# A change to a kernel

A Trainium2 kernel in Tile for eight cores. Each change is traced through the code before it is run; then its result is given, and at the end why.

## The inputs

From the reference program:

~~~python
kernel_name = 'mk_conv_seq_d1_conv_nchw256_124839'
_drawn_inputs = setup_float32
def setup_float32(seed: int = 0):
    np.random.seed(seed)
    _w = jnp.asarray
    def _rec_inputs():
        import jax
        import jax.numpy as jnp
        _gk = jax.random.key(0)
        x = 7.22e-05 + 1 * jax.random.normal(jax.random.fold_in(_gk, 1), (32, 256, 32, 32), jnp.float32)
        return x
    x = _rec_inputs()
    def _L0_conv_setup():
        import jax, jax.numpy as jnp
        import numpy as np
        EPS = 1e-05
        GROUPS = 8
        def group_norm(x, w, b):
            B, C, H, W = x.shape
            xg = x.reshape(B, GROUPS, C // GROUPS, H, W)
            mu = xg.mean(axis=(2, 3, 4), keepdims=True)
            var = xg.var(axis=(2, 3, 4), keepdims=True)
            xn = ((xg - mu) * jax.lax.rsqrt(var + EPS)).reshape(B, C, H, W)
            return xn * w[None, :, None, None] + b[None, :, None, None]
        key = jax.random.key(0)
        ks = jax.random.split(key, 6)
        B, C, H, W = (32, 256, 32, 32)
        x = jax.random.normal(ks[0], (B, C, H, W), dtype=jnp.float32)
        norm_w = jnp.ones((C,), dtype=jnp.float32)
        norm_b = jnp.zeros((C,), dtype=jnp.float32)
        qkv_w = jax.random.normal(ks[1], (3 * C, C), dtype=jnp.float32) * C ** (-0.5)
        proj_w = jax.random.normal(ks[2], (C, C), dtype=jnp.float32) * C ** (-0.5)
        proj_b = jnp.zeros((C,), dtype=jnp.float32)
        return {'x': x, 'norm_w': norm_w, 'norm_b': norm_b, 'qkv_w': qkv_w, 'proj_w': proj_w, 'proj_b': proj_b}
    _L0_conv_all = _L0_conv_setup()
    _L0_conv_in = {k: v for k, v in _L0_conv_all.items() if k in ('norm_w', 'norm_b', 'qkv_w', 'proj_w', 'proj_b', )}
    del _L0_conv_all
    return {
        "x": x,
        "L0_conv_norm_w": _L0_conv_in["norm_w"],
        "L0_conv_norm_b": _L0_conv_in["norm_b"],
        "L0_conv_qkv_w": _L0_conv_in["qkv_w"],
        "L0_conv_proj_w": _L0_conv_in["proj_w"],
        "L0_conv_proj_b": _L0_conv_in["proj_b"],
    }
def setup_float32(seed=0):
    import zlib
    import numpy as np
    out = dict(_drawn_inputs(seed))
    spreads = {'L0_conv_norm_w': (1.0, 0.2), 'L0_conv_norm_b': (0.0, 0.1), 'L0_conv_proj_b': (0.0, 0.1)}
    factors = {}
    for name, (base, spread) in spreads.items():
        noise = np.random.default_rng([zlib.crc32(name.encode()), seed]).standard_normal(out[name].shape)
        drawn = base * np.exp(spread * noise) if base else spread * noise
        out[name] = jnp.asarray(drawn.astype(out[name].dtype))
    for name, factor in factors.items():
        out[name] = (out[name] * factor).astype(out[name].dtype)
    return out
def setup_inputs():
    return {k: jnp.asarray(v).astype(jnp.bfloat16) for k, v in setup_float32(0).items()}
~~~

## The kernel

This version passes the check below.

~~~python
import concourse.bass as bass
import concourse.tile as tile
from concourse import mybir
from concourse.kernels.custom_comms.operand import get_peer_info
from concourse.kernels.custom_comms.mesh import tile_mesh_allgather_device
from concourse.libnrt import ArmIdentity
BF16 = mybir.dt.bfloat16
F32 = mybir.dt.float32
I32 = mybir.dt.int32
ALU = mybir.AluOpType
ACT = mybir.ActivationFunctionType
ENG = mybir.EngineType
AX = mybir.AxisListType
NCORES = 8
C = 256
N = 1024
NIMG = 4
NH = 2
HN = N // NH
CT = 2
MT = N // 128
NS = MT // 2
EPS = 1e-5
SPLIT = (4, 5, 6, 7, 8, 9)
Z_HI = 2.0 ** 60
Z_LO = 2.0 ** -60
def input_shard_spec():
    return {"x": (("core_a", "core_b", "hbm"), None, None, None)}
def _phys_of_logical():
    return {ArmIdentity(k, n=128).logical: ArmIdentity(k, n=128).pa for k in range(128)}
def kernel(tc, ins, outs):
    nc = tc.nc
    x, out = ins["x"], outs[0]
    xv = x.rearrange("b (t p) h w -> b p t (h w)", p=128)
    xd = x.rearrange("b (t p) h w -> b t p (h w)", p=128)
    ov = out.rearrange("b (t p) h w -> b p t (h w)", p=128)
    orv = out.rearrange("(r i) (t p) h w -> i t p r (h w)", p=128, i=NIMG)
    phys = _phys_of_logical()
    blocks = [(i, h, 0, HN) for i in range(NIMG - 1) for h in range(NH)]
    blocks += [(NIMG - 1, h, q0, HN // 2) for h in range(NH) for q0 in (0, HN // 2)]
    NB = len(blocks)
    chunks = [(b, 0, CT) for b in range(NB) if b not in SPLIT]
    chunks += [(b, c2, 1) for b in SPLIT for c2 in range(CT)]
    chunks.sort()
    chunk_of = {(b, c0 + cn - 1): k for k, (b, c0, cn) in enumerate(chunks)}
    with (
        tc.sbuf_pool(name="const", bufs=1) as const,
        tc.sbuf_pool(name="xs", bufs=NIMG) as xs,
        tc.sbuf_pool(name="work", bufs=2) as work,
        tc.sbuf_pool(name="small", bufs=2) as small,
        tc.psum_pool(name="ps_s", bufs=2) as ps_s,
        tc.psum_pool(name="ps_o", bufs=2) as ps_o,
        tc.psum_pool(name="ps_g", bufs=2) as ps_g,
    ):
        recv = const.tile([128, NCORES - 1, NIMG, NH, CT, HN], BF16, name="recv")
        every = const.tile([128, NCORES, 1], F32, name="every")
        bad = const.tile([128, 1], F32, name="bad")
        with (
            tc.collective(
                replica_groups=[list(range(NCORES))], shared_outs=[recv[:], every[:]],
                sems=len(chunks) + 2
            ) as cc,
            tc.manual_schedule(engines={ENG.PE, ENG.DVE, ENG.Activation, ENG.SP, ENG.Pool}),
        ):
            xt = [xs.tile([128, NH, CT, HN], BF16, name="xt") for _ in range(NIMG)]
            wqkv = const.tile([128, 6, C], BF16, name="wqkv")
            wqkv_v = ins["L0_conv_qkv_w"].rearrange("(t p) c -> p t c", p=128)
            wp = const.tile([128, CT, C], BF16, name="wp")
            vecs = const.tile([128, 3, CT], BF16, name="vecs")
            def load_x(eng, i, h):
                eng.dma_start(out=xt[i][:, h], in_=xv[i][:, :, h * HN:(h + 1) * HN])
            nc.scalar.preload_act_table_set("natural_log_exp_and_others")
            for h in range(NH):
                for ct in range(CT):
                    nc.sync.dma_start(out=xt[0][:, h, ct], in_=xv[0][:, ct, h * HN:(h + 1) * HN])
            nc.sync.dma_start(out=wqkv[:, 0:4, :], in_=wqkv_v[:, 0:4, :])
            for k, nm in enumerate(("L0_conv_norm_w", "L0_conv_norm_b", "L0_conv_proj_b")):
                nc.sync.dma_start(
                    out=vecs[:, k, :], in_=ins[nm].rearrange("(t p) -> p t", p=128))
            nc.sync.dma_start(
                out=wp[:], in_=ins["L0_conv_proj_w"].rearrange("(t p) c -> p t c", p=128))
            nc.sync.dma_start(out=wqkv[:, 4:6, :], in_=wqkv_v[:, 4:6, :])
            for i in range(1, NIMG):
                for h in range(NH):
                    load_x(nc.sync, i, h)
            ones = const.tile([128, 512], BF16, name="ones")
            nc.vector.memset(ones[:], 1.0)
            ident = const.tile([128, 128], BF16, name="ident")
            nc.gpsimd.memset(ident[:], 0.0)
            nc.gpsimd.affine_select(
                out=ident[:], in_=ident[:], compare_op=ALU.not_equal, fill=1.0, base=0,
                pattern=[[-1, 128]], channel_multiplier=1)
            gmat = const.tile([128, 128], F32, name="gmat")
            nc.vector.memset(gmat[:], 0.0)
            for g in range(4):
                nc.vector.memset(gmat[32 * g:32 * g + 32, 32 * g:32 * g + 32], 1.0 / 64.0)
            mhalf = const.tile([128, CT], F32, name="mhalf")
            nc.vector.memset(mhalf[:], -0.5)
            zlim = const.tile([128, 2], F32, name="zlim")
            nc.gpsimd.memset(zlim[:, 0:1], -Z_HI)
            nc.gpsimd.memset(zlim[:, 1:2], Z_LO)
            eps = const.tile([128, 1], F32, name="eps")
            nc.gpsimd.memset(eps[:], EPS)
            vecf = const.tile([128, 3, CT], F32, name="vecf")
            def warm(k):
                ps = ps_s.tile([128, 2, HN], F32, name="s")
                for _ in range(k):
                    nc.tensor.matmul(ps[:, 0, :], ones[:, :128], ones[:], start=True, stop=True)
            hs, gs, vs, norms = {}, {}, {}, {}
            def norm_stats(i, h, cts=range(CT)):
                if i not in norms:
                    norms[i] = {"st": small.tile([128, NH, CT, 6], F32, name="st"),
                                "mv": small.tile([128, NH, CT, 2], F32, name="mv")}
                for ct in cts:
                    nc.vector.bn_stats(norms[i]["st"][:, h, ct, :], xt[i][:, h, ct, :])
            def norm_stats_act(i, h, ct):
                mv = norms[i]["mv"]
                junk = small.tile([128, HN], BF16, name="junk")
                nc.scalar.activation(junk[:], xt[i][:, h, ct, :], ACT.Square, scale=HN ** -0.5,
                                     accum_out=mv[:, h, ct, 1:2])
                nc.scalar.activation(junk[:], xt[i][:, h, ct, :], ACT.Identity, scale=1.0 / HN,
                                     accum_out=mv[:, h, ct, 0:1])
            def norm_aggr(h, ct):
                nc.vector.bn_aggr(norms[0]["mv"][:, h, ct], norms[0]["st"][:, h, ct])
            def norm_second(h, ct):
                mv = norms[0]["mv"][:, h, ct]
                nc.vector.scalar_tensor_tensor(mv[:, 1:2], mv[:, 0:1], mv[:, 0:1], mv[:, 1:2],
                                               ALU.mult, ALU.add)
            def norm_pre(i, eng):
                st = norms[i]["st"][:].rearrange("p h t s -> p (h t) s")
                mv = norms[i]["mv"][:].rearrange("p h t s -> p (h t) s")
                for k in range(NH * CT):
                    nc.vector.bn_aggr(mv[:, k, :], st[:, k])
                sq = small.tile([128, NH * CT], F32, name="sq")
                eng.tensor_tensor(sq[:], mv[:, :, 0], mv[:, :, 0], ALU.mult)
                eng.tensor_tensor(mv[:, :, 1], mv[:, :, 1], sq[:], ALU.add)
                mv = norms[i]["mv"]
                eng.tensor_tensor(mv[:, 0], mv[:, 0], mv[:, 1], ALU.add)
            def norm_mm(i, halves=1):
                ps = ps_g.tile([128, CT, 2], F32, name="ps")
                for h in range(halves):
                    nc.tensor.matmul(ps[:].rearrange("p t s -> p (t s)"), gmat[:],
                                     norms[i]["mv"][:, h].rearrange("p t s -> p (t s)"),
                                     start=h == 0, stop=h == halves - 1)
                norms[i]["ps"] = ps
            def norm_post(i, eng):
                gm = small.tile([128, CT, 2], F32, name="gm")
                nc.scalar.copy(gm[:], norms[i]["ps"][:])
                var = small.tile([128, CT], F32, name="var")
                eng.tensor_tensor(var[:], gm[:, :, 0], gm[:, :, 0], ALU.mult)
                eng.tensor_tensor(var[:], gm[:, :, 1], var[:], ALU.subtract)
                eng.tensor_scalar(var[:], var[:], 0.0, EPS, ALU.max, ALU.add)
                rstd = small.tile([128, CT], F32, name="rstd")
                nc.gpsimd.tensor_tensor(rstd[:], var[:], mhalf[:], ALU.pow)
                ab = small.tile([128, 2, CT], F32, name="ab")
                eng.tensor_tensor(ab[:, 0], rstd[:], vecf[:, 0], ALU.mult)
                eng.tensor_tensor(ab[:, 1], gm[:, :, 0], ab[:, 0], ALU.mult)
                eng.tensor_tensor(ab[:, 1], vecf[:, 1], ab[:, 1], ALU.subtract)
                norms[i]["ab"] = ab
                hs[i] = work.tile([128, CT, N], BF16, name="h_sb")
            def norm_post_first():
                gp = norms[0]["ps"]
                var = small.tile([128, CT], F32, name="var")
                sq = small.tile([128, CT], F32, name="sqm")
                nc.scalar.activation(sq[:], gp[:, :, 0], ACT.Square)
                nc.vector.tensor_tensor(var[:], gp[:, :, 1], sq[:], ALU.subtract)
                nc.vector.tensor_scalar(var[:], var[:], 0.0, None, ALU.max)
                lnv = small.tile([128, CT], F32, name="lnv")
                nc.scalar.activation(lnv[:], var[:], ACT.Ln, bias=eps[:])
                rstd = small.tile([128, CT], F32, name="rstd")
                nc.scalar.activation(rstd[:], lnv[:], ACT.Exp, scale=-0.5)
                mw = small.tile([128, CT], F32, name="mw")
                nc.vector.scalar_tensor_tensor(mw[:], gp[:, :, 0], -1.0, vecf[:, 0], ALU.mult,
                                               ALU.mult)
                nc.vector.tensor_copy(msb[:].rearrange("p t c -> p (t c)"), mps[:])
                ab = small.tile([128, 2, CT], F32, name="ab")
                nc.vector.tensor_tensor(ab[:, 0], rstd[:], vecf[:, 0], ALU.mult)
                for ct in range(CT):
                    nc.vector.scalar_tensor_tensor(
                        ab[:, 1, ct:ct + 1], mw[:, ct:ct + 1], rstd[:, ct:ct + 1],
                        vecf[:, 1, ct:ct + 1], ALU.mult, ALU.add)
                norms[0]["ab"] = ab
                hs[0] = work.tile([128, CT, N], BF16, name="h_sb")
            def norm_apply(i, ct, halves, on_act=False):
                ab = norms[i]["ab"]
                h0, h1 = halves
                o = hs[i][:, ct, h0 * HN:h1 * HN].rearrange("p (h n) -> p h n", h=h1 - h0)
                if on_act:
                    nc.scalar.activation(o, xt[i][:, h0:h1, ct, :], ACT.Identity,
                                         scale=ab[:, 0, ct:ct + 1], bias=ab[:, 1, ct:ct + 1])
                else:
                    nc.vector.tensor_scalar(o, xt[i][:, h0:h1, ct, :], ab[:, 0, ct:ct + 1],
                                            ab[:, 1, ct:ct + 1], ALU.mult, ALU.add)
            def gproj(i, k, evac, spare=False):
                if k == 0:
                    gs[i] = work.tile([128, CT, N], BF16, name="g_sb")
                h, c2 = divmod(k, CT)
                ps = (ps_o.tile([128, 512], F32, name="po") if spare else
                      ps_g.tile([128, 512], F32, name="ps"))
                for ct in range(CT):
                    nc.tensor.matmul(ps[:], msb[:, ct, c2 * 128:(c2 + 1) * 128],
                                     hs[i][:, ct, h * HN:(h + 1) * HN],
                                     start=ct == 0, stop=ct == 1)
                evac(gs[i][:, c2, h * HN:(h + 1) * HN], ps[:])
            def vproj(i, k, evac):
                if k == 0:
                    vs[i] = work.tile([128, MT, C], BF16, name="v_sb")
                ps = ps_g.tile([128, 512], F32, name="ps")
                for q in range(2):
                    mt = 2 * k + q
                    for ct in range(CT):
                        nc.tensor.matmul(ps[:, q * C:(q + 1) * C],
                                         hs[i][:, ct, mt * 128:(mt + 1) * 128],
                                         wvp[:, ct, :], start=ct == 0, stop=ct == 1)
                evac(vs[i][:, 2 * k:2 * k + 2, :].rearrange("p m c -> p (m c)"), ps[:])
            pts, pss, rzs, pzs, pos = {}, {}, {}, {}, {}
            def cols(b):
                i, h, q0, w = blocks[b]
                return i, h, slice(q0, q0 + w), w, 1024 // w
            def wide(dt, k, w, size, name):
                t = work.tile([128, size], dt, name=name)
                return t[:, :k * w].rearrange("p (k w) -> p k w", w=w)
            def scores(b, j):
                i, h, qs, w, kt = cols(b)
                if j == 0:
                    pts[b] = wide(BF16, MT, w, MT * HN, "pt")
                pt = pts[b]
                ps = ps_s.tile([128, kt, w], F32, name="s")
                for k in range(kt):
                    mt = kt * j + k
                    for ct in range(CT):
                        nc.tensor.matmul(ps[:, k, :], hs[i][:, ct, mt * 128:(mt + 1) * 128],
                                         gs[i][:, ct, h * HN + qs.start:h * HN + qs.stop],
                                         start=ct == 0, stop=ct == 1)
                nc.scalar.activation(pt[:, kt * j:kt * (j + 1), :], ps[:], ACT.Exp,
                                     scale=C ** -0.5)
            def tree(b, kt, name="s1"):
                while kt > 1:
                    kt //= 2
                    w = cols(b)[3]
                    s1 = wide(BF16, kt, w, HN, name)
                    nc.vector.tensor_tensor(s1[:], pss[b][:, 0:kt], pss[b][:, kt:2 * kt], ALU.add)
                    pss[b] = s1
            def keysum(b, j):
                w, kt = cols(b)[3:]
                pt = pts[b]
                if kt == NS:
                    first = pss.get(b)
                    pss[b] = pt[:, kt * j:kt * (j + 1)]
                    tree(b, kt, "s0" if j == 0 else "s1")
                    if j == 1:
                        both = wide(BF16, 1, w, w, "s2")
                        nc.vector.tensor_tensor(both, first[:], pss[b][:], ALU.add)
                        pss[b] = both
                    return
                if j == 1:
                    pss[b] = wide(BF16, kt, w, N, "sm")
                    nc.vector.tensor_tensor(pss[b][:], pt[:, 0:kt], pt[:, kt:2 * kt], ALU.add)
                elif j > 1:
                    nc.vector.tensor_tensor(pss[b][:], pss[b][:], pt[:, kt * j:kt * (j + 1)],
                                            ALU.add)
                if kt * (j + 1) == MT:
                    tree(b, kt)
            zbad = const.tile([128, NB, 2], F32, name="zbad")
            def zcheck(b):
                pz = pzs[b]
                for k in range(2):
                    junk = small.tile([128, HN], BF16, name="zjunk")
                    nc.scalar.activation(junk[:, :pz.shape[-1]], pz[:], ACT.Relu,
                                         scale=1.0 - 2.0 * k, bias=zlim[:, k:k + 1],
                                         accum_out=zbad[:, b, k:k + 1])
            def zsum(b, more=(), check=True):
                w = cols(b)[3]
                pz = ps_g.tile([128, w], F32, name="ps")
                parts = [pss[b][:, 0], *more]
                for k, part in enumerate(parts):
                    nc.tensor.matmul(pz[:], ones[:, :128], part, start=k == 0,
                                     stop=k == len(parts) - 1)
                lz = wide(F32, 1, w, HN, "lz")[:, 0]
                nc.scalar.activation(lz, pz[:], ACT.Ln)
                rz = wide(F32, 1, w, HN, "rz")[:, 0]
                nc.scalar.activation(rz, lz, ACT.Exp, scale=-1.0)
                rzs[b] = rz
                pzs[b] = pz
                if check:
                    zcheck(b)
            def pv(b, c2, m0, m1):
                i, h, qs, w, kt = cols(b)
                if m0 == 0:
                    pos[b, c2] = ps_o.tile([128, w], F32, name="po")
                for mt in range(m0, m1):
                    nc.tensor.matmul(pos[b, c2][:], vs[i][:, mt, c2 * 128:(c2 + 1) * 128],
                                     pts[b][:, mt, :], start=mt == 0, stop=mt == MT - 1)
            def finish(b, c2, eng=nc.vector):
                i, h, qs, w, kt = cols(b)
                t = wide(F32, 1, w, HN, "t")[:, 0]
                nc.vector.tensor_tensor(t, pos[b, c2][:], rzs[b], ALU.mult)
                o = xt[i][:, h, c2, qs]
                if b < NB - 2:
                    eng.scalar_tensor_tensor(o, t, vecf[:, 2, c2:c2 + 1], o, ALU.add, ALU.add)
                else:
                    eng.tensor_tensor(o, t, xpb[:, c2, qs], ALU.add)
                if (b, c2) in chunk_of:
                    send(chunk_of[b, c2])
            def own_store(b, c2):
                i, h, qs, w, kt = cols(b)
                nc.scalar.dma_start(out=ov[i][:, c2, h * HN + qs.start:h * HN + qs.stop],
                                    in_=xt[i][:, h, c2, qs])
            sent = cc.sems[len(chunks) + 1]
            def sends_done():
                for arm in tc.SwitchCoreId([ENG.Pool], n=128):
                    rank = arm.logical % NCORES
                    if rank != 0:
                        p = get_peer_info(arm.pa, phys[arm.logical - rank])
                        cc.wait_inc(sent, len(chunks) * bin(p.peer_dma_mask).count("1"),
                                    acquire_for_writing=[t[:] for t in xt], block_collective=True)
            def send(k):
                b, c0, cn = chunks[k]
                i, h, qs, w, kt = cols(b)
                cs = slice(c0, c0 + cn)
                for arm in tc.SwitchCoreId([ENG.Pool, ENG.SP], n=128):
                    rank = arm.logical % NCORES
                    dst = phys[arm.logical - rank]
                    if rank != 0:
                        p = get_peer_info(arm.pa, dst)
                        cc.remote_dma(
                            recv[:, rank - 1, i, h, cs, qs], xt[i][:, h, cs, qs], remote_sem=cc.sems[k],
                            local_sem=sent, pid=p.peer_pid, routing_id=p.peer_routing_id,
                            dma_engine_mask=p.peer_dma_mask)
                    else:
                        inc = sum(
                            bin(get_peer_info(phys[arm.logical + r], dst).peer_dma_mask).count("1")
                            for r in range(1, NCORES))
                        if k == 0:
                            cc.wait_entry_barrier(synchronizes=[])
                        ohs = slice(h * HN + qs.start, h * HN + qs.stop)
                        if b < NB - 2:
                            nc.sync.dma_start(out=ov[i][:, cs, ohs], in_=xt[i][:, h, cs, qs])
                        cc.wait_inc(cc.sems[k], inc, acquire=[recv[:, :, i, h, cs, qs]])
                        for c2 in range(c0, c0 + cn):
                            nc.sync.dma_start(out=orv[i, c2][:, 1:, ohs],
                                              in_=recv[:, :, i, h, c2, qs])
            act_evac = nc.scalar.copy
            dve_evac = nc.vector.tensor_copy
            warm(9)
            norm_stats(0, 0, (0,))
            norm_stats_act(0, 0, 1)
            norm_aggr(0, 0)
            norm_stats(0, 1, (0,))
            norm_second(0, 0)
            norm_stats(0, 1, (1,))
            norm_aggr(1, 0)
            norm_aggr(1, 1)
            norm_second(1, 0)
            norm_second(1, 1)
            norm_mm(0, NH)
            msb = const.tile([128, CT, C], BF16, name="msb")
            mps = ps_o.tile([128, 512], F32, name="po")
            for ct in range(CT):
                for ot in range(CT):
                    nc.tensor.matmul(mps[:, ct * C:(ct + 1) * C],
                                     wqkv[:, ot, ct * 128:(ct + 1) * 128],
                                     wqkv[:, 2 + ot, :], start=ot == 0, stop=ot == 1)
            nc.vector.tensor_copy(vecf[:], vecs[:])
            norm_post_first()
            wpt = const.tile([128, CT, C], BF16, name="wpt")
            pt_ = ps_g.tile([128, 1024], BF16, name="ps")
            for ot in range(CT):
                for c2 in range(CT):
                    nc.tensor.transpose(pt_[:, (2 * ot + c2) * 128:(2 * ot + c2 + 1) * 128],
                                        wp[:, c2, ot * 128:(ot + 1) * 128], ident[:])
            nc.scalar.copy(wpt[:].rearrange("p t c -> p (t c)"), pt_[:, :512])
            warm(5)
            norm_apply(0, 0, (0, 1))
            norm_apply(0, 1, (0, 1))
            norm_apply(0, 0, (1, 2), on_act=True)
            norm_apply(0, 1, (1, 2))
            for k in range(2):
                gproj(0, k, act_evac if k % 2 else dve_evac)
            wvp = const.tile([128, CT, C], BF16, name="wvp")
            ps = ps_o.tile([128, 512], F32, name="po")
            for ct in range(CT):
                for ot in range(CT):
                    nc.tensor.matmul(ps[:, ct * C:(ct + 1) * C],
                                     wqkv[:, 4 + ot, ct * 128:(ct + 1) * 128],
                                     wpt[:, ot, :], start=ot == 0, stop=ot == 1)
            nc.scalar.copy(wvp[:].rearrange("p t c -> p (t c)"), ps[:])
            for k in range(2, 4):
                gproj(0, k, act_evac if k % 2 else dve_evac, spare=k > 2)
            xpb = const.tile([128, CT, HN], F32, name="xpb")
            for b in range(NB - 1):
                i, h, qs, w, kt = cols(b)
                ns = MT // kt
                nxt = i + 1
                first = h == 0 and qs.start == 0
                for j in range(ns):
                    scores(b, j)
                    if first and nxt < NIMG and j == (2 if b == 0 else 0):
                        norm_mm(nxt)
                        norm_post(nxt, nc.gpsimd)
                    s0, s1 = 4 * j // ns, 4 * (j + 1) // ns
                    for s in range(s0, s1):
                        if first:
                            vproj(i, s, act_evac)
                        elif nxt < NIMG:
                            for k in ((), (0,), (1,), (2, 3))[s] if b == 1 else (s,):
                                gproj(nxt, k, act_evac)
                        if b > 0:
                            c2, q = divmod(s, 2)
                            late = blocks[b - 1][3] < HN
                            if s == 1 and not late:
                                zsum(b - 1)
                            pv(b - 1, c2, q * 4, (q + 1) * 4)
                            if s == 1 and late:
                                zsum(b - 1)
                            if s == 1:
                                finish(b - 1, 0)
                    if first and nxt < NIMG:
                        if b == 0 and j < NH:
                            norm_stats(nxt, j)
                        if b == 0 and j == 1:
                            norm_pre(nxt, nc.gpsimd)
                        if j == 3 or b > 0 and j == 2:
                            for ct in range(CT) if b == 0 else (j - 2,):
                                norm_apply(nxt, ct, (0, NH))
                    elif not first and nxt + 1 < NIMG:
                        if j < NH:
                            norm_stats(nxt + 1, j)
                        elif j == NH:
                            norm_pre(nxt + 1, nc.gpsimd)
                    keysum(b, j)
                if b > 0:
                    finish(b - 1, 1)
                if b == 2:
                    for c2 in range(CT):
                        nc.gpsimd.tensor_scalar(xpb[:, c2], xt[NIMG - 1][:, NH - 1, c2],
                                                vecf[:, 2, c2:c2 + 1], None, ALU.add)
            a, b = NB - 2, NB - 1
            half = MT // 2
            scores(b, 0)
            pv(a, 0, 0, MT)
            zsum(a, check=False)
            keysum(b, 0)
            finish(a, 0)
            scores(b, 1)
            own_store(a, 0)
            zcheck(a)
            pv(a, 1, 0, MT)
            late = wide(BF16, half // 2, HN // 2, N, "sm")
            nc.vector.tensor_tensor(late, pts[b][:, half:half + half // 2],
                                    pts[b][:, half + half // 2:], ALU.add)
            finish(a, 1)
            pv(b, 0, 0, half)
            zsum(b, [late[:, m] for m in range(half // 2)], check=False)
            own_store(a, 1)
            pv(b, 0, half, MT)
            finish(b, 0)
            zcheck(b)
            own_store(b, 0)
            pv(b, 1, 0, MT)
            finish(b, 1)
            own_store(b, 1)
            nc.vector.tensor_reduce(bad[:], zbad[:], AX.XY, ALU.max)
            cc.remote_dma_broadcast_einops(
                every[:], bad[:], remote_sem=cc.sems[len(chunks)], repeat="R p f -> S p R f")
            sends_done()
            cc.wait_inc(cc.sems[len(chunks)], 16, acquire=[every[:]])
            flag = const.tile([128, 2], F32, name="flag")
            nc.vector.tensor_reduce(flag[:, 0:1], every[:], AX.XY, ALU.max)
            flagi = const.tile([128, 1], I32, name="flagi")
            nc.vector.tensor_scalar(flagi[:], flag[:, 0:1], 0.0, None, ALU.is_gt)
        redo = nc.values_load(flagi[0:1, 0:1], min_val=0, max_val=1,
                              skip_runtime_bounds_check_because="the result of a comparison")
        with tc.If(redo, preferred_fallthrough_block=False):
            flat = recv[:].rearrange("p a b c d e -> p (a b c d e)")
            n = NH * CT * HN
            with tc.For_i(0, NIMG) as img:
                i = 0
                norms.clear()
                xf = xs.tile([128, CT, N], BF16, name="xt")
                xt[i] = xf[:].rearrange("p c (h n) -> p h c n", h=NH)
                for ct in range(CT):
                    nc.gpsimd.dma_start(
                        out=xf[:, ct],
                        in_=xd[bass.ds(img, 1), ct].rearrange("b p n -> p (b n)"))
                for h in range(NH):
                    norm_stats(i, h)
                norm_pre(i, nc.vector)
                norm_mm(i)
                norm_post(i, nc.vector)
                for ct in range(CT):
                    norm_apply(i, ct, (0, NH))
                for k in range(4):
                    gproj(i, k, dve_evac)
                    vproj(i, k, act_evac)
                with tc.For_i(0, N, 128) as q0:
                    qs = bass.ds(q0, 128)
                    ps = ps_s.tile([128, 2, HN], F32, name="s")
                    for k in range(2):
                        for ct in range(CT):
                            nc.tensor.matmul(ps[:, k, :], gs[i][:, ct, qs],
                                             hs[i][:, ct, k * HN:(k + 1) * HN],
                                             start=ct == 0, stop=ct == 1)
                    mx = small.tile([128, 4], F32, name="mx")
                    nc.vector.tensor_reduce(mx[:, 0:1], ps[:], AX.XY, ALU.max)
                    nc.vector.tensor_scalar(mx[:, 1:2], mx[:, 0:1], -(C ** -0.5), None, ALU.mult)
                    p_sb = work.tile([128, N], BF16, name="sm")
                    nc.scalar.activation(p_sb[:], ps[:].rearrange("p k q -> p (k q)"), ACT.Exp,
                                         scale=C ** -0.5, bias=mx[:, 1:2], accum_out=mx[:, 2:3])
                    nc.vector.reciprocal(mx[:, 3:4], mx[:, 2:3])
                    nc.vector.tensor_scalar(p_sb[:], p_sb[:], mx[:, 3:4], None, ALU.mult)
                    pt_ = ps_g.tile([128, N], BF16, name="ps")
                    for mt in range(MT):
                        nc.tensor.transpose(pt_[:, mt * 128:(mt + 1) * 128],
                                            p_sb[:, mt * 128:(mt + 1) * 128], ident[:])
                    pt = wide(BF16, MT, 128, MT * HN, "pt")
                    nc.scalar.copy(pt.rearrange("p m q -> p (m q)"), pt_[:])
                    po = ps_o.tile([128, CT, 128], F32, name="po")
                    for c2 in range(CT):
                        for mt in range(MT):
                            nc.tensor.matmul(po[:, c2], vs[i][:, mt, c2 * 128:(c2 + 1) * 128],
                                             pt[:, mt, :], start=mt == 0, stop=mt == MT - 1)
                        nc.vector.scalar_tensor_tensor(
                            xf[:, c2, qs], po[:, c2], vecf[:, 2, c2:c2 + 1], xf[:, c2, qs],
                            ALU.add, ALU.add)
                nc.gpsimd.tensor_copy(flat[:, bass.ds(img * n, n)],
                                      xf[:].rearrange("p c n -> p (c n)"))
            for i in range(NIMG):
                a = NIMG * n + (i % 3) * NCORES * n
                got = flat[:, a:a + NCORES * n].rearrange("p (r f) -> p r f", r=NCORES)
                tile_mesh_allgather_device(
                    tc, got, flat[:, i * n:(i + 1) * n], "R p f -> S p R f",
                    replica_groups=[list(range(NCORES))])
                got = got.rearrange("p r (c n) -> p r c n", c=CT)
                for c2 in range(CT):
                    nc.gpsimd.dma_start(out=orv[i, c2], in_=got[:, :, c2])
~~~

## The check

Each version is built for the chip and then run in the instruction-level simulator with its race detector on. The run must end, and the outputs must be finite and agree with the reference within bounds. A version can fail by a data race, a semaphore race, a deadlock, NaN or inf, wrong values, a read of memory that it has not written, or a refusal by the build. The simulator fills memory that was never written with NaN and refuses most reads of bytes that still belong to an earlier tile. Tile gives a tile its slot at its first write; tiles of one tag take their slots in the order in which the code first writes them, while other ready work may be reordered; a deadlock over slots is found when the kernel is built.

## Change 1, to the kernel above

~~~diff
--- before.py
+++ after.py
@@ -1,6 +1,7 @@
 import concourse.bass as bass
 import concourse.tile as tile
 from concourse import mybir
+from concourse.bass_isa import ReduceOp
 from concourse.kernels.custom_comms.operand import get_peer_info
 from concourse.kernels.custom_comms.mesh import tile_mesh_allgather_device
 from concourse.libnrt import ArmIdentity
@@ -94,6 +95,10 @@
             nc.vector.memset(gmat[:], 0.0)
             for g in range(4):
                 nc.vector.memset(gmat[32 * g:32 * g + 32, 32 * g:32 * g + 32], 1.0 / 64.0)
+            gmask = const.tile([128, 4, 2 * CT], F32, name="gmask")
+            nc.vector.memset(gmask[:], 0.0)
+            for g in range(4):
+                nc.vector.memset(gmask[32 * g:32 * g + 32, g], 0.125)
             mhalf = const.tile([128, CT], F32, name="mhalf")
             nc.vector.memset(mhalf[:], -0.5)
             zlim = const.tile([128, 2], F32, name="zlim")
@@ -126,26 +131,37 @@
                 mv = norms[0]["mv"][:, h, ct]
                 nc.vector.scalar_tensor_tensor(mv[:, 1:2], mv[:, 0:1], mv[:, 0:1], mv[:, 1:2],
                                                ALU.mult, ALU.add)
-            def norm_pre(i, eng):
+            def norm_pre(i):
+                pool = nc.gpsimd
                 st = norms[i]["st"][:].rearrange("p h t s -> p (h t) s")
                 mv = norms[i]["mv"][:].rearrange("p h t s -> p (h t) s")
                 for k in range(NH * CT):
                     nc.vector.bn_aggr(mv[:, k, :], st[:, k])
                 sq = small.tile([128, NH * CT], F32, name="sq")
-                eng.tensor_tensor(sq[:], mv[:, :, 0], mv[:, :, 0], ALU.mult)
-                eng.tensor_tensor(mv[:, :, 1], mv[:, :, 1], sq[:], ALU.add)
+                pool.tensor_tensor(sq[:], mv[:, :, 0], mv[:, :, 0], ALU.mult)
+                pool.tensor_tensor(mv[:, :, 1], mv[:, :, 1], sq[:], ALU.add)
                 mv = norms[i]["mv"]
-                eng.tensor_tensor(mv[:, 0], mv[:, 0], mv[:, 1], ALU.add)
-            def norm_mm(i, halves=1):
+                pool.tensor_tensor(mv[:, 0], mv[:, 0], mv[:, 1], ALU.add)
+                each = mv[:, 0].rearrange("p t s -> p (t s)")
+                m4 = small.tile([128, 4, 2 * CT], F32, name="m4")
+                pool.tensor_tensor(m4[:], gmask[:],
+                                   each.unsqueeze(1).to_broadcast([128, 4, 2 * CT]), ALU.mult)
+                r4 = small.tile([128, 4, 2 * CT], F32, name="r4")
+                pool.partition_all_reduce(r4[:].rearrange("p g k -> p (g k)"),
+                                          m4[:].rearrange("p g k -> p (g k)"), 128, ReduceOp.add)
+                pool.tensor_tensor(r4[:], r4[:], gmask[:], ALU.mult)
+                pool.tensor_tensor(r4[:, 0:2], r4[:, 0:2], r4[:, 2:4], ALU.add)
+                pool.tensor_tensor(r4[:, 0], r4[:, 0], r4[:, 1], ALU.add)
+                norms[i]["gm"] = r4[:, 0].rearrange("p (t s) -> p t s", s=2)
+            def norm_mm(i):
                 ps = ps_g.tile([128, CT, 2], F32, name="ps")
-                for h in range(halves):
+                for h in range(NH):
                     nc.tensor.matmul(ps[:].rearrange("p t s -> p (t s)"), gmat[:],
                                      norms[i]["mv"][:, h].rearrange("p t s -> p (t s)"),
-                                     start=h == 0, stop=h == halves - 1)
+                                     start=h == 0, stop=h == NH - 1)
                 norms[i]["ps"] = ps
-            def norm_post(i, eng):
-                gm = small.tile([128, CT, 2], F32, name="gm")
-                nc.scalar.copy(gm[:], norms[i]["ps"][:])
+            def norm_post(i):
+                eng, gm = nc.gpsimd, norms[i]["gm"]
                 var = small.tile([128, CT], F32, name="var")
                 eng.tensor_tensor(var[:], gm[:, :, 0], gm[:, :, 0], ALU.mult)
                 eng.tensor_tensor(var[:], gm[:, :, 1], var[:], ALU.subtract)
@@ -271,19 +287,26 @@
                                          accum_out=zbad[:, b, k:k + 1])
             def zsum(b, more=(), check=True):
                 w = cols(b)[3]
+                if w == HN:
+                    pz = work.tile([128, w], F32, name="z")
+                    nc.gpsimd.partition_all_reduce(pz[:], pss[b][:, 0], 128, ReduceOp.add)
+                    pzs[b] = pz
+                    return
                 pz = ps_g.tile([128, w], F32, name="ps")
                 parts = [pss[b][:, 0], *more]
                 for k, part in enumerate(parts):
                     nc.tensor.matmul(pz[:], ones[:, :128], part, start=k == 0,
                                      stop=k == len(parts) - 1)
-                lz = wide(F32, 1, w, HN, "lz")[:, 0]
-                nc.scalar.activation(lz, pz[:], ACT.Ln)
-                rz = wide(F32, 1, w, HN, "rz")[:, 0]
-                nc.scalar.activation(rz, lz, ACT.Exp, scale=-1.0)
-                rzs[b] = rz
                 pzs[b] = pz
+                zinv(b)
                 if check:
                     zcheck(b)
+            def zinv(b):
+                w = cols(b)[3]
+                rz = wide(F32, 1, w, HN, "rz")[:, 0]
+                nc.scalar.activation(rz, pzs[b][:], ACT.Ln)
+                nc.scalar.activation(rz, rz, ACT.Exp, scale=-1.0)
+                rzs[b] = rz
             def pv(b, c2, m0, m1):
                 i, h, qs, w, kt = cols(b)
                 if m0 == 0:
@@ -353,7 +376,7 @@
             norm_aggr(1, 1)
             norm_second(1, 0)
             norm_second(1, 1)
-            norm_mm(0, NH)
+            norm_mm(0)
             msb = const.tile([128, CT, C], BF16, name="msb")
             mps = ps_o.tile([128, 512], F32, name="po")
             for ct in range(CT):
@@ -396,8 +419,7 @@
                 for j in range(ns):
                     scores(b, j)
                     if first and nxt < NIMG and j == (2 if b == 0 else 0):
-                        norm_mm(nxt)
-                        norm_post(nxt, nc.gpsimd)
+                        norm_post(nxt)
                     s0, s1 = 4 * j // ns, 4 * (j + 1) // ns
                     for s in range(s0, s1):
                         if first:
@@ -409,7 +431,8 @@
                             c2, q = divmod(s, 2)
                             late = blocks[b - 1][3] < HN
                             if s == 1 and not late:
-                                zsum(b - 1)
+                                zinv(b - 1)
+                                zcheck(b - 1)
                             pv(b - 1, c2, q * 4, (q + 1) * 4)
                             if s == 1 and late:
                                 zsum(b - 1)
@@ -419,18 +442,21 @@
                         if b == 0 and j < NH:
                             norm_stats(nxt, j)
                         if b == 0 and j == 1:
-                            norm_pre(nxt, nc.gpsimd)
-                        if j == 3 or b > 0 and j == 2:
-                            for ct in range(CT) if b == 0 else (j - 2,):
-                                norm_apply(nxt, ct, (0, NH))
+                            norm_pre(nxt)
+                        if b > 0 and j >= 2:
+                            norm_apply(nxt, j - 2, (0, NH))
                     elif not first and nxt + 1 < NIMG:
                         if j < NH:
+                            if b == 1:
+                                norm_apply(nxt, j, (0, NH))
                             norm_stats(nxt + 1, j)
                         elif j == NH:
-                            norm_pre(nxt + 1, nc.gpsimd)
+                            norm_pre(nxt + 1)
                     keysum(b, j)
                 if b > 0:
                     finish(b - 1, 1)
+                if w == HN:
+                    zsum(b)
                 if b == 2:
                     for c2 in range(CT):
                         nc.gpsimd.tensor_scalar(xpb[:, c2], xt[NIMG - 1][:, NH - 1, c2],
@@ -485,9 +511,8 @@
                         in_=xd[bass.ds(img, 1), ct].rearrange("b p n -> p (b n)"))
                 for h in range(NH):
                     norm_stats(i, h)
-                norm_pre(i, nc.vector)
-                norm_mm(i)
-                norm_post(i, nc.vector)
+                norm_pre(i)
+                norm_post(i)
                 for ct in range(CT):
                     norm_apply(i, ct, (0, NH))
                 for k in range(4):
~~~

### Trace

1. The diff, hunk by hunk:
   - Import of `ReduceOp`.
   - New constant `gmask` [128,4,4] F32: zeros, then 0.125 in slot g on partitions 32g to 32g+31.
   - `norm_pre` moves wholly to Pool except `bn_aggr`. New tags are `m4` and `r4` in `small`, and a cross-partition sum feeds `norms[i]["gm"]`.
   - `norm_mm` serves image 0 only, with NH fixed. `norm_post` reads `gm` from SBUF, so tag `gm` goes.
   - `zsum` for w == 512 fills a new `work` tag `z` by a Pool reduction and returns early. `zinv` does Ln then Exp in `rz`, and tag `lz` goes.
   - Call sites: the `norm_mm(nxt)` call is dropped. `zinv`+`zcheck` replace `zsum` for wide blocks, and `zsum(b)` moves to the end of its own block. `norm_apply` for image 1 moves from block 0, j == 3, to block 1, j = 0 and 1.
   - Redo loop: `norm_pre(i)` and `norm_post(i)`, with `norm_mm` dropped.

2. `gmask` arithmetic. `m4[:, g]` holds 0.125·each only on group g's partitions. The reduction leaves the sum of group g in slot g on every partition. Multiplying by `gmask` again keeps the own slot at 0.125·0.125 = 1/64 of the sum, and the two adds fold four slots into slot 0. This equals the old `gmat` entry `1.0 / 64.0`. `each` is [128,4] and its broadcast is [128,4,4], which matches. All operands are in SBUF, so Pool's lack of PSUM access is not touched.

3. Is `gm` set before `norm_post` reads it? Image 1: block 0 runs `norm_stats(1, 0)` at j=0, `norm_stats(1, 1)` and `norm_pre(1)` at j=1, and `norm_post(1)` at the top of j=2. Image 2: `norm_pre(2)` is at block 1, j=2, and `norm_post(2)` at block 2, j=0. Image 3 does the same in blocks 3 and 4. `norm_post` also makes `hs[i]`, so the name `hs[1]` exists from block 0 on. The redo loop writes `gm` in `norm_pre` directly before use. Names are in order.

4. SBUF space is tight, so the sum is needed. With 32-byte rounding of small tiles:
   - `recv` 114688, `every` 32, xs 16384: 131104.
   - Larger constants (wqkv, wp, ones, ident, gmat, msb, wpt, wvp, xpb): 13056. The small ones: about 352.
   - `work` twice 31232 (h_sb, g_sb, v_sb 4096 each, pt 8192, s0 and s1 1024, s2 512, sm, lz, rz, t 2048 each): 62464.
   - `small` twice about 2464: 4928.
   
   The total before is about 211904. The change adds 64 (`gmask`), 256 (`m4`, `r4`) and 4096 (`z`), and removes 4096 (`lz`) and 64 (`gm`): about 212160. The Trainium skill's page on SBUF gives about 208 KiB usable, 212992 bytes. It fits, with some 800 bytes left.

5. Softmax sums. Blocks 0 to 5 have w = 512. `zsum(0)` runs after block 0's last `keysum`, when `pss[0]` is the final tree result of shape [128,1,512], so `pss[b][:, 0]` is 512 wide. In block 1 at s == 1, `zinv(0)` reads `pzs[0]`, then `finish(0, 0)` uses `rzs[0]`. Block 6 handles block 5 with `late` False and the same order. Blocks 6 to 9 keep the PSUM path and call `zinv` inside `zsum`. Tag `z` has two slots; `zinv` and `zcheck` of block b−1 precede the write for block b+1 in the code. No read before a write shows here.

6. The moved `norm_apply`. In block 1 (i=0, h=1, `first` False, nxt=1), kt = 1024/512 = 2, ns = 4, so s = j on each trip. Each trip issues `scores`, then the s loop, then the `elif not first` branch. The s loop holds the unchanged line `for k in ((), (0,), (1,), (2, 3))[s] if b == 1 else (s,)`. By hand:
   - j=0: k is empty. Then `norm_apply(1, 0, (0, 2))` writes `hs[1][:, 0, 0:1024]`.
   - j=1: k = 0, so `gproj(1, 0)` is issued. After it, `norm_apply(1, 1, (0, 2))` writes `hs[1][:, 1, 0:1024]`.
   - j=2: `gproj(1, 1)`.
   - j=3: `gproj(1, 2)` and `gproj(1, 3)`.

   Does `gproj(1, 0)` need ct = 1? Its loop is `for ct in range(CT)` with operand `hs[i][:, ct, h * HN:(h + 1) * HN]`. For k=0, h=0, so it reads `hs[1][:, 0, 0:512]` and `hs[1][:, 1, 0:512]`. The second read stands before the only write of that half.

7. Could another line have filled `hs[1][:, 1]`? The old condition `if j == 3 or b > 0 and j == 2` did both ct in block 0. The new `if b > 0 and j >= 2` excludes block 0, and for b > 0 sits under `first`, so it does not run in block 1. `norm_post(1)` only calls `work.tile`. `h_sb` has two slots; `hs[0]` holds one, `hs[1]` is the second tile of the tag, first written at j=0. No earlier tile has occupied that second slot, so the 1024 bytes per partition read by the matmul were never written.

8. Does synchronisation rescue it? A dependency tracker follows program order: the matmul has no earlier writer of those bytes to wait on, and the later `tensor_scalar` must wait for the matmul's read. With PE and DVE under `manual_schedule`, no printed line exchanges the two. The read is therefore certain to see unwritten memory rather than being a race.

9. Later images: `norm_apply(2, 0)` and `norm_apply(2, 1)` run in block 2 at j=2 and 3, and `gproj(2, 0)` only in block 3. Image 3 likewise uses block 4, then block 5. The fault is confined to image 1, chunk 0 of g.

10. Weighing. The Pool arithmetic, the moved sums and the space hold on the printed lines. Whether `partition_all_reduce` accepts bf16 in and F32 out or takes scratch, the Trainium skill does not say, so nothing rests on that. The ordering in block 1 fails on every schedule: a PE read of the second half of `hs[1]` before its write. NaN would follow from the same bytes, but the unwritten read comes first. The forecast is a failure by a read of never-written memory.

Verdict before the run: it reads memory that it has not written, or goes out of bounds (chance of passing: 4 in 100).

### Result

The version read memory that it had not written, or went out of bounds.

~~~text
concourse.bass_interp.WorkerFailure: Worker process crashed during simulation: 1 (exit code 1), 2 (exit code 1), 3 (exit code 1), 4 (exit code 1), 5 (exit code 1), 6 (exit code 1), 7 (exit code 1), 8 (exit code 1)
Worker 1 raised RuntimeError: Attempt to read data for sbuf tensor h_sb_333 (id: 51) accessed memory that's uninitialized
(The other workers' errors are in this exception's `raised`, and on stderr.)
~~~

## Trying a fix

Steps 6 and 7 found it: the uninitialized `h_sb_333` in worker 1's message is `hs[1]`, whose half `ct` = 1 `gproj(1, 0)` reads at j=1 before `norm_apply(1, 1)`. The repair holds chunk 0 back to j=2 and leaves the moved `norm_apply` calls alone.

~~~diff
--- before.py
+++ after.py
@@ -426,5 +426,5 @@
                             vproj(i, s, act_evac)
                         elif nxt < NIMG:
-                            for k in ((), (0,), (1,), (2, 3))[s] if b == 1 else (s,):
+                            for k in ((), (), (0, 1), (2, 3))[s] if b == 1 else (s,):
                                 gproj(nxt, k, act_evac)
                         if b > 0:
~~~

Both halves of `hs[1]` are written by the end of j=1, and all four `gproj(1, k)` calls follow at j=2 and j=3, still ahead of block 2's scores. Two projections in one trip fit the two `ps` slots, as j=3 already shows, and no tile is added. Images 2 and 3 already had this order. What remains is a fault hidden behind the early stop, perhaps in the Pool reductions of bf16 sums or the redo branch. Chance of passing: 80 in 100.

The patched version passed the check.

The run confirms the order: with chunks 0 and 1 both projected at j=2, the read of `hs[1]` passes, and nothing further showed behind the early stop; the patched version was not run on a chip. The patch cures the fault and keeps the change. It gives up projection work at j=1, between the two `norm_apply` calls. Calling `norm_apply(nxt, j, (0, NH))` ahead of the `s` loop would also put the write first.

## Why change 1 failed

A matmul has to stand in the code after the writes of every slice it reads, because a tracker that follows program order has no earlier writer to make it wait for; this comes from the code's order and from the stated check. Before the change, block 0 filled both `ct` halves at `j == 3`, before block 1 projected anything. A chip (not run) would be harmed too: the matmul would take whatever bytes lie there into `g`.

The trace in hindsight. The forecast was right. Step 6 decided it, by running block 1 trip by trip and noticing that `gproj(1, 0)` needs both `ct` halves; step 7 showed that no other line had filled the second. Step 9 confines the fault to "chunk 0 of g", which holds: `gproj(1, 1)` follows at `j` = 2. Step 8 rests partly on how the tracker treats program order, and the result agrees. The patched version settles step 10's doubt about `partition_all_reduce` for the build and simulator only.

To carry over. When a producer call is moved to another trip of a software-pipelined loop, run that trip statement by statement and check that every slice the consumer reads, over all of its inner loop, is written earlier in the issue order.
